# A change to a kernel

A Trainium2 kernel in raw Bass. Each change is traced through the code before it is run; then its result is given, and at the end why.

## The inputs

From the reference program:

~~~python
kernel_name = 'mk_adaln_attn_ffn_d2_seqx_r8_e5ac83'
~~~

The reference program's inputs, by name, type and shape:

~~~text
x: float32 [8, 128, 512]
itok_B_1_14: int32 [8]
itok_B_3_7: int32 [8]
itok_B_9_3973: int32 [8]
itok_Bx16_0_63: int32 [8, 16]
itok_B_207_1644: int32 [8]
L0_cond_weight: float32 [16, 512, 512]
L0_attn_Wq: float32 [512, 512]
L0_attn_Wk: float32 [512, 512]
L0_attn_Wv: float32 [512, 512]
L0_attn_Wo: float32 [512, 512]
L0_cond2_A: float32 [8, 512, 16]
L0_cond2_B: float32 [8, 16, 512]
L0_ffn_A_w: float32 [512, 512]
L0_ffn_B_w: float32 [512, 512]
L0_ffn_Wq_w: float32 [16, 512]
L0_ffn_keys: float32 [64, 16]
L1_cond_conv_w: float32 [1, 1, 5]
L1_attn_w_qkv: float32 [512, 6144]
L1_attn_w_o: float32 [4096, 512]
L1_cond2_Wq: float32 [4096, 512]
L1_cond2_Wk: float32 [1024, 512]
L1_cond2_Wv: float32 [1024, 512]
L1_cond2_Wo: float32 [512, 4096]
L1_cond2_q_norm_w: float32 [128]
L1_cond2_k_norm_w: float32 [128]
L1_cond2_k_cache: float32 [64, 32, 8, 128]
L1_cond2_v_cache: float32 [64, 32, 8, 128]
L1_ffn_gamma: float32 [512]
L1_ffn_beta: float32 [512]
L1_ffn_w1: float32 [512, 512]
L1_ffn_b1: float32 [512]
L1_ffn_w3: float32 [512, 512]
L1_ffn_b3: float32 [512]
~~~

## The kernel

This version passes the check below. Parts that the changes do not touch are left out, as marked.

~~~python
from contextlib import ExitStack
import numpy as np
import concourse.bass as bass
from concourse import mybir
ALU = mybir.AluOpType
ACT = mybir.ActivationFunctionType
AX = mybir.AxisListType.X
F32 = mybir.dt.float32
F32R = mybir.dt.float32r
BF16 = mybir.dt.bfloat16
I32 = mybir.dt.int32
P = 128
B = 8
D = 512
KT = D // P
# ... lines 16 to 21 left out
G, GH, HD = 8, 4, 128
ITEMS = G * B
# ... lines 24 to 28 left out
CHUNKS = CACHED // P
# ... lines 30 to 32 left out
MAGIC = 12582912.0
TWO_PI_HI, TWO_PI_MID, TWO_PI_LO = 6.28125, 0.0019354820251464844, -1.7484556025237907e-07
EPS_RMS, EPS_LN = 1e-6, 1e-5
# ... lines 36 to 52 left out
    inv = (1.0 / 10000.0 ** (np.arange(0, HD0, 2, dtype=np.float32) / HD0)).astype(np.float32)
# ... lines 54 to 69 left out
    root = np.sqrt(np.maximum(rel, 0).astype(np.float32))
    bias = slopes[None, :, None] * root[:, None, :]
    return np.where(rel[:, None, :] >= 0, bias, -NEG).astype(np.float32).reshape(P, G * GH * P)
class Chain:
    def __init__(self, eng, sem, n=0):
        self.eng, self.sem, self.n = eng, sem, n
    def at(self, n):
        self.n = n
    def mark(self, ins):
        ins.then_inc(self.sem, 1)
        self.n = self.n + 1
        return self.n
    def link(self, ins, after=None):
        n = self.mark(ins)
        self.eng.wait_ge(self.sem, n)
        if after:
            after(self.eng)
def wait(eng, sem, n):
    if not isinstance(n, int) or n > 0:
        eng.wait_ge(sem, n)
def pick(ap, i, n=1):
    return ap[:, bass.ds(i, n), :].rearrange("p a b -> p (a b)")
def heads(ap, n):
    return ap.rearrange("p (h d) -> p h d", h=n)
def build(nc, T):
    ctx = ExitStack()
    with ctx:
        def sb(name, shape, dt=F32):
            return ctx.enter_context(nc.sbuf_tensor(name, shape, dt))
        def sem(name):
            return ctx.enter_context(nc.semaphore(name))
        PS = ctx.enter_context(nc.psum_tensor("PS", [P, 8, 512], F32))
        def bank(k, n=512, a=0):
            return PS[:, k, a:a + n]
        consts = sb("consts", [P, NKEPT])
        x_res = sb("x_res", [P, B, D])
        identb = sb("identb", [P, P], BF16)
# ... lines 107 to 113 left out
        halves = sb("pool_constants", [P, 24])
# ... lines 115 to 117 left out
        rows = sb("rows", [P, G, B, CHUNKS], I32)
# ... lines 119 to 122 left out
        first, second, third = ExitStack(), ExitStack(), ExitStack()
        with first:
            def sb1(name, shape, dt=F32):
                return first.enter_context(nc.sbuf_tensor(name, shape, dt))
            arena = sb1("arena", [P, 30560])
        with second:
            def sb2(name, shape, dt=F32):
                return second.enter_context(nc.sbuf_tensor(name, shape, dt))
# ... lines 131 to 146 left out
        with third:
            def sb3(name, shape, dt=F32):
                return third.enter_context(nc.sbuf_tensor(name, shape, dt))
# ... lines 150 to 155 left out
        ident = cst["ident"]
        def area(a, n):
            return arena[:, a:a + n]
# ... lines 159 to 207 left out
        s_sc, s_max, s_pr = sem("scores0"), sem("max0"), sem("probs0")
# ... lines 209 to 211 left out
        s_dve0, s_msk = sem("dve_chain"), sem("layer0_masks")
# ... lines 213 to 222 left out
        counted = {"dve": 0, "pool": 0}
# ... lines 224 to 547 left out
            def normalise(b, j):
                n = QUADS * b + j
                dve.wait_ge(s_pr, n + 1)
                ch.link(dve.reciprocal(rinv[:, j % 4, :], rsum[:, j % 4, :]))
                dve.tensor_tensor(heads(prob[:, j % 4, :], 4), heads(prob[:, j % 4, :], 4),
                                  rinv[:, j % 4, :].unsqueeze(2).broadcast_to([P, 4, P]), ALU.mult).then_inc(s_pn, 1)
# ... lines 554 to 721 left out
        def act_layer0(act, gate, hi_of_gated, hi_of_weights1, hi_of_out_weights1, kv_copies1, q_head_copy, kT_copy1):
# ... lines 723 to 782 left out
            def cycle(b):
                more, after = b + 1 < B, b + 2 < B
# ... lines 785 to 883 left out
        a1_g, a1_xT, a1_xh, a1_xl = sem("a1_x_gated"), sem("a1_x_transposed"), sem("a1_x_hi"), sem("a1_x_lo")
# ... lines 885 to 897 left out
        acc2 = bigbuf.rearrange("p (b n) -> p b n", b=B)
        s_setup, s_row0, s_rope = sem("paged_inputs"), sem("cache_rows0"), sem("rope_tables")
        s_alibi = sem("alibi_loaded")
        s_chp = sem("pool_chain")
# ... lines 902 to 917 left out
        def pool_tables(pool):
# ... lines 919 to 933 left out
            for w in range(2):
# ... lines 935 to 937 left out
                src = angle0
                for part in (TWO_PI_HI, TWO_PI_MID, TWO_PI_LO):
                    ch.link(pool.tensor_scalar(part_a, aturn, -part, None, ALU.mult))
                    ch.link(pool.tensor_tensor(angle[:, w, :], part_a, src, ALU.add))
                    src = angle[:, w, :]
# ... lines 943 to 975 left out
        a2_q, a2_kv, a2_kcT = sem("a2_q"), sem("a2_kv"), sem("a2_cached_k_transposed")
# ... lines 977 to 980 left out
        a2_kch, a2_kcl = sem("a2_cached_k_hi"), sem("a2_cached_k_lo")
        a2_qT, a2_qTh, a2_qTl = sem("a2_q_transposed"), sem("a2_qT_hi"), sem("a2_qT_lo")
        a2_kT, a2_kTh, a2_kTl = sem("a2_k_transposed"), sem("a2_kT_hi"), sem("a2_kT_lo")
        a2_sc, a2_max, a2_ex = sem("a2_scores"), sem("a2_max"), sem("a2_exp")
# ... lines 985 to 987 left out
        a2_oh, a2_ol, a2_out, a2_acc = sem("a2_oT_hi"), sem("a2_oT_lo"), sem("a2_out"), sem("a2_added")
# ... lines 989 to 991 left out
        def pool_masks(pool):
            pool.wait_ge(a1_xT, B)
            for b in range(B):
                pool.tensor_scalar(keymask[:, b, 0:CACHED], cst["iota"], clen[:, b:b + 1], -NEG,
# ... lines 996 to 1006 stand in the diff
            for g in range(G):
                wait(sp, a1_wl, QPARTS * g)
                sp.dma_start(stage_qkv.rearrange("p t n -> p (t n)"),
                             T["wqkv1"][g, :, :, :].rearrange("p t n -> p (t n)")).then_inc(a1_w, 16)
                wait(sp, a1_wol, GH * g)
                sp.dma_start(stage_out.rearrange("p h n -> p (h n)"),
                             T["wo1"][g, :, :, :].rearrange("p h n -> p (h n)")).then_inc(a1_wo, 16)
# ... lines 1014 to 1019 stand in the diff
                wait(sp, a2_wl, QPARTS * g)
                sp.dma_start(stage_qkv.rearrange("p t n -> p (t n)"),
                             T["wqkv2"][g, :, :, :].rearrange("p t n -> p (t n)")).then_inc(a2_w, 16)
                wait(sp, a2_wol, GH * g)
# ... lines 1024 to 1032 stand in the diff
            return n // GH, n % GH
        X_BANK = 7, 6, 4, 5, 4, 6, 6, 7
# ... lines 1035 to 1037 left out
        def pe_attentions(pe):
# ... lines 1039 to 1051 left out
            def project_q_head(n, ks=range(KT)):
                u, r = unit_of(n)
                g, half = u // 2, u % 2
# ... lines 1055 to 1105 left out
            def project_out1(i):
                last = i == ITEMS - 1
# ... lines 1108 to 1119 left out
            def step1(i):
# ... lines 1121 to 1127 left out
                    turn_x(i - FROM_X)
                if i >= 1:
# ... lines 1130 to 1135 stand in the diff
                elif i == ITEMS - 3:
                    project_q(0, (0,))
# ... lines 1138 to 1155 left out
                elif i < 3:
                    project_q_head(2 * i + 3)
                elif n < ITEMS:
                    project_q_head(n, (3,))
                elif i == ITEMS - 3:
# ... lines 1161 to 1166 stand in the diff
                    pe.wait_ge(a1_ol, b + FROM_X)
                else:
                    wait(pe, a2_ol, b + FROM_X - ITEMS)
                    pe.wait_ge(a1_ol, ITEMS)
                for t in range(KT):
                    mm = pe.transpose(bank(6, P, t * P), x_res[:, b, t * P:(t + 1) * P], ident)
# ... lines 1173 to 1217 left out
            def scores(i):
# ... lines 1219 to 1221 left out
                for h in range(GH):
                    if h == 0:
                        wait(pe, a2_acc, i - 1)
                        if i == 0:
                            pe.wait_ge(a1_max, ITEMS)
                    if h == 2 and i == 0:
                        pe.wait_ge(a1_pTl, ITEMS)
# ... lines 1229 to 1234 stand in the diff
                        for c in range(2):
                            pe.matmul(bank(SCORE_BANK[h] + half, HALF), qT2[0][:, h, :],
                                      kT2[c][:, half * HALF:(half + 1) * HALF], start=(c == 0), stop=False)
                    for half in range(2):
                        mm = pe.matmul(bank(SCORE_BANK[h] + half, HALF), qT2[1][:, h, :],
                                       kT2[0][:, half * HALF:(half + 1) * HALF], start=False, stop=True)
# ... lines 1241 to 1269 left out
            def project_out(i):
                pe.wait_ge(a2_ol, i + 1)
                pe.wait_ge(a2_wol, GH * (i // B + 1))
                wait(pe, a2_acc, i)
                if i + 1 < ITEMS:
                    pe.wait_ge(a2_max, 4 * (i + 1) + 4)
                for h in range(GH):
                    for j, (a, c) in enumerate(PARTS):
                        mm = pe.matmul(bank(0), o2[a][:, h, :], w_out[c][:, h, :],
                                       start=(h == 0 and j == 0), stop=(h == GH - 1 and j == 2))
                mm.then_inc(a2_out, 1)
            def step(i):
# ... lines 1282 to 1294 left out
                more = i + 2 < ITEMS
# ... lines 1296 to 1301 left out
                if more:
                    project_q(i + 2, (0,) if new_weights else (2,))
                weigh(i, 1)
                if i + 1 < ITEMS:
# ... lines 1306 to 1322 stand in the diff
            def lo_of_gated(b):
                dve.wait_ge(a1_xh, b + 1)
                dve.tensor_tensor(x_lo[:, :, b, :], heads(bank(X_BANK[b]), KT), x_hi[:, :, b, :],
                                  ALU.subtract).then_inc(a1_xl, 1)
# ... lines 1327 to 1358 left out
            def lo_of_o1(i):
                dve.wait_ge(a1_oh, i + 1)
                dve.tensor_tensor(o2[1][:].rearrange("p h n -> p (h n)"), bank(6),
                                  o2[0][:].rearrange("p h n -> p (h n)"), ALU.subtract).then_inc(a1_ol, 1)
            def step1(i):
                g, b = group_of(i)
# ... lines 1365 to 1370 stand in the diff
                if i == 0:
# ... lines 1372 to 1406 left out
                        lo_of_out_weights1(g, h)
# ... lines 1408 to 1413 stand in the diff
            def lo_of_weights(g, t):
                dve.wait_ge(a2_wh, QPARTS * g + t + 1)
                a, b, k = (0, GH * HD, slice(t, t + 1)) if t < KT else (GH * HD, QKV, slice(0, KT))
                dve.tensor_tensor(w_qkv[1][:, k, a:b], stage_qkv[:, k, a:b], w_qkv[0][:, k, a:b],
                                  ALU.subtract).then_inc(a2_wl, 1)
# ... lines 1419 to 1422 left out
            def rotate_q(n):
# ... lines 1424 to 1426 left out
                src, tmp = heads(bank(7), GH), heads(swapped2[:, 0:GH * P], GH)
# ... lines 1428 to 1436 left out
            def rotate_k(n):
# ... lines 1438 to 1440 left out
                k, tmp = qk2[:, GH * P:], swapped2[:, GH * P:]
# ... lines 1442 to 1477 left out
            def normalise(i, h):
                dve.wait_ge(a2_ri, 2 * i + 1)
                dve.tensor_scalar(pr2[:, h, :], pr2[:, h, :], ri2[:, h:h + 1], None, ALU.mult).then_inc(a2_nd, 1)
# ... lines 1481 to 1486 left out
            def lo_of_o(i):
                dve.wait_ge(a2_oh, i + 1)
                dve.tensor_tensor(o2[1][:].rearrange("p h n -> p (h n)"), bank(6),
                                  o2[0][:].rearrange("p h n -> p (h n)"), ALU.subtract).then_inc(a2_ol, 1)
            def add(i):
                g, b = group_of(i)
                dve.wait_ge(a2_out, i + 1)
                if g == 0:
                    dve.tensor_copy(acc2[:, b, :], bank(0)).then_inc(a2_acc, 1)
                else:
                    dve.tensor_tensor(acc2[:, b, :], bank(0), acc2[:, b, :], ALU.add).then_inc(a2_acc, 1)
            def step(i):
# ... lines 1499 to 1504 stand in the diff
                    lo_of_o(i - 1)
                reciprocals(i, (0, 1))
                normalise(i, 0)
                normalise(i, 1)
# ... lines 1509 to 1511 left out
                if more:
                    rotate_q(i + 1)
                    rotate_k(i + 1)
                if i + ITEMS - FROM_X < B:
# ... lines 1516 to 1527 stand in the diff
                if more:
# ... lines 1529 to 1538 left out
                lo_of_probs(i, 3)
# ... lines 1540 to 1548 stand in the diff
            dve.wait_ge(s_rope, 1)
# ... lines 1550 to 1558 stand in the diff
                wait(act, a1_xT, b - 1)
                act.activation(hb[:, b % 2, :], x_res[:, b, :], ACT.Copy, scale=gate8[:, b:b + 1]).then_inc(a1_g, 1)
            def hi_of_gated(b):
                act.wait_ge(a1_xT, b + 1)
                act.activation(x_hi[:, :, b, :], heads(bank(X_BANK[b]), KT), ACT.Copy).then_inc(a1_xh, 1)
# ... lines 1564 to 1593 left out
            def exps1(i):
                act.wait_ge(a1_max, i + 1)
                for h in range(GH):
                    op = act.activation(pr1(i)[:, h * P:(h + 1) * P], pr1(i)[:, h * P:(h + 1) * P], ACT.Exp,
                                        bias=nm1[:, h:h + 1], scale=-1.0, accum_out=rs1[:, h:h + 1])
# ... lines 1599 to 1606 left out
            def step1(i):
# ... lines 1608 to 1623 left out
                    hi_of_cached_k(0)
# ... lines 1625 to 1630 stand in the diff
                if i in (1, 2):
# ... lines 1632 to 1648 left out
                elif i < 3:
                    q_head_copy(2 * i + 3)
                elif i + 1 + GH < ITEMS:
                    q_head_copy(i + 1 + GH)
                if i == ITEMS - 3:
# ... lines 1654 to 1659 stand in the diff
            def hi_of_weights(g, t):
# ... lines 1661 to 1711 left out
            def normalise(i, h):
                act.wait_ge(a2_ri, 2 * i + 2)
                act.activation(pr2[:, h, :], pr2[:, h, :], ACT.Copy, scale=ri2[:, h:h + 1]).then_inc(a2_na, 1)
# ... lines 1715 to 1720 left out
            def hi_of_o(i):
                act.wait_ge(a2_pv, NC * (i + 1))
                if i:
                    act.wait_ge(a2_out, i)
                else:
                    act.wait_ge(a1_out, ITEMS)
                act.activation(o2[0][:].rearrange("p h n -> p (h n)"), bank(6), ACT.Copy).then_inc(a2_oh, 1)
            def step(i):
                g, b = group_of(i)
                more, after = i + 1 < ITEMS, i + 2 < ITEMS
# ... lines 1731 to 1736 left out
                if more:
                    k_squares(i + 1)
# ... lines 1739 to 1744 stand in the diff
                    hi_of_x(i + ITEMS - FROM_X)
                hi_of_probs(i, 0)
                hi_of_probs(i, 1)
# ... lines 1748 to 1753 stand in the diff
                    hi_of_out_weights(g, 0)
                    hi_of_out_weights(g, 1)
                hi_of_probs(i, 2)
                if more:
# ... lines 1758 to 1764 left out
                    hi_of_out_weights(g, 3)
# ... lines 1766 to 1779 stand in the diff
                g, b = group_of(n)
                wait(pool, a2_kcT, n)
                for c in range(CHUNKS):
                    pool.indirect_dma_start(out=kcache[:, c, :], out_offset=None, in_=T["kcache"],
                                            in_offset=bass.IndirectOffsetOnAxis(ap=rows[:, g, b, c:c + 1], axis=0)
# ... lines 1785 to 1792 left out
            def lo_of_cached_v(n):
                pool.wait_ge(a2_vch, n + 1)
                pool.tensor_tensor(vc2[1][:].rearrange("p c d -> p (c d)"), vcache[:].rearrange("p c d -> p (c d)"),
                                   vc2[0][:].rearrange("p c d -> p (c d)"), ALU.subtract).then_inc(a2_vcl, 1)
            def factors(n):
                pool.wait_ge(a2_sqq, n + 1)
                pool.wait_ge(a2_sqk, n + 1)
# ... lines 1800 to 1805 stand in the diff
            load_values(0)
            factors(0)
            load_keys(1)
            for i in range(ITEMS):
                lo_of_cached_v(i)
                if i + 1 < ITEMS:
                    load_values(i + 1)
# ... lines 1813 to 1990 stand in the diff
                sp.dma_start(T["out"][bass.ds(b, 1), :, :].rearrange("b s d -> s b d"),
                             x_res[:, bass.ds(b, 1), :]).then_inc(s_store, 16)
            sp.wait_ge(s_store, 16 * B)
        block = ctx.enter_context(nc.Block())
        @block.sync
# ... lines 1996 to 2021 stand in the diff
    arrays = layout({k: np.asarray(v) for k, v in inputs.items()})
    nc = bacc.Bacc("TRN2", target_bir_lowering=False, num_devices=1)
    T = {k: nc.dram_tensor(f"in_{k}", a.shape, mybir.dt.from_np(a.dtype), kind="ExternalInput").ap()
         for k, a in arrays.items()}
    T["out"] = nc.dram_tensor("out_x", (B, P, D), F32, kind="ExternalOutput").ap()
# ... lines 2027 to 2065 left out
~~~

## The check

Each version is built for the chip and then run in the instruction-level simulator with its race detector on. The run must end, and the outputs must be finite and agree with the reference within bounds. A version can fail by a data race, a semaphore race, a deadlock, NaN or inf, wrong values, a read of memory that it has not written, or a refusal by the build. The simulator fills memory that was never written with NaN and refuses most reads of bytes that still belong to an earlier tile.

## Change 1, to the kernel above

~~~diff
--- before.py
+++ after.py
@@ -996,11 +996,40 @@
                                    ALU.is_ge, ALU.mult).then_inc(a2_mask, 1)
                 pool.memset(keymask[:, b, CACHED:NKEY], 0.0).then_inc(a2_mask, 1)
         ALIBI_PART = G * GH // 2
+        UNITS_Q = 2 * KT
+        unit_rows = [area(20480 + D * s, D) for s in range(2)]
+        unit_q16 = [area(21504 + D // 2 * s, D // 2).bitcast(BF16) for s in range(2)]
+        unit_T16 = [area(22016 + D // 2 * s, D // 2).bitcast(BF16) for s in range(2)]
+        unit_step, unit_inv = area(30208, UNITS_Q), area(30208 + UNITS_Q, UNITS_Q)
+        wT_kept = nc.dram_tensor("quantised_weights", [P, 2, KT, D], BF16).ap()
+        step_kept = nc.dram_tensor("weight_steps", [UNITS_Q * P], F32).ap()
+        UNIT_ITEM = [10 + 8 * (n // 2) + 2 * (n % 2) for n in range(UNITS_Q)]
+        s_wn, s_wst = sem("quant_weights_loaded"), sem("quant_weights_kept")
+        s_sc, s_qa, s_qc = sem("row_steps"), sem("rows_scaled"), sem("rows_clamped")
+        s_hq, s_hT, s_hTc = sem("rows_quantised"), sem("quantised_transposed"), sem("quantisedT_copied")
+        s_lin, s_dr, s_act, s_gelu = sem("linear"), sem("linear1_read"), sem("gelu_input"), sem("gelu")
+        s_ev, s_dq, s_fin = sem("linear2_scaled"), sem("linear2_dequantised"), sem("sequence_done")
+        s_var, s_ln, s_fi = sem("variances"), sem("rows_normalised"), sem("quant_inputs_loaded")
+        def hbank(k, half=0):
+            return bank(k).bitcast(BF16)[:, half * D:(half + 1) * D]
         def sp_attentions(sp):
             def table(part):
                 h = part * ALIBI_PART
                 sp.dma_start(alibi[:, h:h + ALIBI_PART, :].rearrange("p h n -> p (h n)"),
                              T["alibi"][:, h * P:(h + ALIBI_PART) * P]).then_inc(s_alibi, 16)
+            def load_units(first):
+                if first == 0:
+                    sp.wait_ge(a1_xT, B)
+                for n in (first, first + 1):
+                    wait(sp, s_hq, n - 1)
+                    t = n % KT
+                    sp.dma_start(unit_rows[n % 2], T["w3" if n >= KT else "w1"][t * P:(t + 1) * P, :]).then_inc(s_wn, 16)
+            def keep_units(first):
+                for n in (first, first + 1):
+                    sp.wait_ge(s_hTc, n + 1)
+                    t = n % KT
+                    sp.dma_start(wT_kept[:, n // KT, :, t * P:(t + 1) * P],
+                                 unit_T16[n % 2].rearrange("p (k n) -> p k n", k=KT)).then_inc(s_wst, 16)
             sp.wait_ge(s_prec, 3)
             table(0)
             sp.wait_ge(s_ymm, B)
@@ -1014,6 +1043,12 @@
                 if g == 0:
                     sp.wait_ge(s_x2, B)
                     table(1)
+                if 3 <= g < 7:
+                    keep_units(2 * g - 6)
+                if 2 <= g < 6:
+                    load_units(2 * g - 4)
+            sp.wait_ge(s_sc, UNITS_Q)
+            sp.dma_start(step_kept.rearrange("(n p) -> p n", p=P), unit_step, allow_slow_non_contiguous=True).then_inc(s_wst, 16)
             sp.wait_ge(a1_wl, QPARTS * G)
             sp.wait_ge(a1_wol, GH * G)
             for g in range(G):
@@ -1024,9 +1059,31 @@
                 sp.dma_start(stage_out.rearrange("p h n -> p (h n)"),
                              T["wo2"][g, :, :, :].rearrange("p h n -> p (h n)")).then_inc(a2_wo, 16)
             sp.wait_ge(a2_wl, QPARTS * G)
+            sp.wait_ge(s_wst, 16 * (UNITS_Q + 1))
+            sp.dma_start(wT16.rearrange("p w t n -> p (w t n)"),
+                         wT_kept.rearrange("p w t n -> p (w t n)")).then_inc(s_fi, 16)
+            sp.dma_start(wrow.rearrange("p w n -> p (w n)"), step_kept.partition_broadcast(P)).then_inc(s_fi, 16)
             sp.wait_ge(a2_wol, GH * G)
-            for w, name in enumerate(("w1", "w3")):
-                sp.dma_start(wnat[w], T[name].rearrange("(t p) n -> p t n", p=P)).then_inc(s_fi, 16)
+            for w, (bias, ln) in enumerate((("b1", "gamma"), ("b3", "beta"))):
+                sp.dma_start(lnrow[:, w, :], T[ln].partition_broadcast(P)).then_inc(s_fi, 16)
+                sp.dma_start(brow[:, w, :], T[bias].partition_broadcast(P)).then_inc(s_fi, 16)
+        wT16 = area(0, KT * D).bitcast(BF16).rearrange("p (w t n) -> p w t n", w=2, t=KT)
+        wrow = area(2048, 2 * D).rearrange("p (w n) -> p w n", w=2)
+        brow = area(3072, 2 * D).rearrange("p (w n) -> p w n", w=2)
+        lnrow = area(4096, 2 * D).rearrange("p (w n) -> p w n", w=2)
+        XT_TILE = B * P
+        h16 = [area(5120 + XT_TILE * w, D // 2).bitcast(BF16) for w in range(2)]
+        hT16 = [area(5120 + XT_TILE * (2 + w), D // 2).bitcast(BF16) for w in range(2)]
+        stats, mv = area(9216, 6 * B).rearrange("p (b n) -> p b n", b=B), area(9264, 2 * B).rearrange("p (b n) -> p b n", b=B)
+        var, rstd, magic = area(9280, B), area(9288, B), area(9296, 2)
+        qstep, qinv = area(9304, 2 * B), area(9320, 2 * B)
+        idle = area(9336, 1)
+        LAST = ITEMS - B
+        ORDER = [(0, 0), (1, 0)]
+        for _b in range(2, B - 2):
+            ORDER += [(_b - 2, 1), (_b, 0)]
+        ORDER += [(4, 1), (6, 0), (5, 1), (6, 1), (7, 0), (7, 1)]
+        NTH = {bw: n + UNITS_Q for n, bw in enumerate(ORDER)}
         qT1 = qT1a, qT1b
         PARTS = (0, 0), (0, 1), (1, 0)
         def unit_of(n):
@@ -1130,6 +1187,8 @@
                     project_out1(i - 1)
                 if i == 1:
                     turn_gated(B - 1)
+                if i - 2 in UNIT_ITEM:
+                    turn_unit(UNIT_ITEM.index(i - 2))
                 n = i + 1 + GH
                 if 3 <= i and n < ITEMS:
                     project_q_head(n, (0,))
@@ -1161,6 +1220,12 @@
                     project_q(0, (3,))
                 elif i == ITEMS - 1:
                     project_q(1)
+            def turn_unit(n):
+                pe.wait_ge(s_hq, n + 1)
+                wait(pe, s_hTc, n)
+                for k in range(KT):
+                    mm = pe.transpose(hbank(7)[:, k * P:(k + 1) * P], unit_q16[n % 2][:, k * P:(k + 1) * P], identb[:])
+                mm.then_inc(s_hT, 1)
             def turn_x(b):
                 pe.wait_ge(a1_acc, ITEMS - B + b + 1)
                 if b + FROM_X < ITEMS:
@@ -1229,6 +1294,11 @@
                         pe.wait_ge(a1_acc, ITEMS - 1)
                     if h == 0 and i == 1:
                         pe.wait_ge(a1_acc, ITEMS)
+                    if h == 0 and i > LAST + 2:
+                        pe.wait_ge(s_dr, i - LAST - 2)
+                    if h == 1 and i > LAST + 2:
+                        pe.wait_ge(s_hTc, NTH[i - LAST - 3, 0] + 1)
+                        wait(pe, s_ev, i - LAST - 4)
                     if h == GH - 1:
                         pe.wait_ge(a2_max, 4 * i + 1)
                     for half in range(2):
@@ -1306,17 +1376,65 @@
                     turn_k(i + 1)
                 turn_probs(i, 3)
                 turn_probs(i, 4)
+                b = i - LAST
+                if b >= 4:
+                    turn_hidden(b - 4, 1, i)
+                if b >= 2:
+                    turn_hidden(b - 2, 0, i)
                 if more:
                     project_q(i + 2, (1, 2, 3) if new_weights else (3,))
                 weigh(i, 2)
+                if b >= 4:
+                    linear(b - 4, 1, 2, i)
                 weigh(i, 3)
+                if b >= 2:
+                    linear(b - 2, 0, 0, i)
                 weigh(i, 4)
+            def turn_hidden(b, w, i=None, bk=3):
+                n = NTH[b, w]
+                pe.wait_ge(s_hq, n + 1)
+                if i is not None and i + 1 < ITEMS:
+                    pe.wait_ge(a2_kcl, i + 2)
+                else:
+                    pe.wait_ge(a2_max, 4 * ITEMS)
+                if i is None:
+                    pe.wait_ge(s_hTc, n)
+                for k in range(KT):
+                    mm = pe.transpose(hbank(bk, w)[:, k * P:(k + 1) * P], h16[w][:, k * P:(k + 1) * P], identb[:])
+                mm.then_inc(s_hT, 1)
+            def linear(b, w, bk, i=None):
+                pe.wait_ge(s_hTc, NTH[b, w] + 1)
+                pe.wait_ge(s_fi, 16 * 2)
+                if i is not None and w == 0:
+                    pe.wait_ge(a2_acc, i)
+                elif i is not None and i + 1 < ITEMS:
+                    pe.wait_ge(a2_kTl, i + 2)
+                for k in range(KT):
+                    mm = pe.matmul(bank(bk), hT16[w][:, k * P:(k + 1) * P], wT16[:, w, k, :],
+                                   start=(k == 0), stop=(k == KT - 1))
+                mm.then_inc(s_lin, 1)
+            def quantised_end():
+                turn_hidden(4, 1)
+                linear(4, 1, 2)
+                project_out(ITEMS - 1)
+                turn_hidden(6, 0, bk=1)
+                linear(6, 0, 7)
+                turn_hidden(5, 1)
+                linear(5, 1, 4)
+                turn_hidden(6, 1)
+                linear(6, 1, 5)
+                turn_hidden(7, 0, bk=1)
+                pe.wait_ge(s_ev, 5)
+                linear(7, 0, 2)
+                turn_hidden(7, 1)
+                pe.wait_ge(s_dr, 7)
+                linear(7, 1, 7)
             ffn_out, last_conv = pe_layer0(pe, turn_gated, project_q_head, project_kv1, turn_k1)
             for i in range(ITEMS):
                 step1(i)
             for i in range(ITEMS):
                 step(i)
-            project_out(ITEMS - 1)
+            quantised_end()
         def dve_attentions(dve):
             ch = Chain(dve, s_ch2)
             hh = HD // 2
@@ -1365,6 +1483,10 @@
                 softmax_max1(i)
                 if i == 1:
                     lo_of_gated(B - 1)
+                if i in UNIT_ITEM:
+                    unit_steps(UNIT_ITEM.index(i))
+                if i - 1 in UNIT_ITEM:
+                    quantise_unit(UNIT_ITEM.index(i - 1))
                 if i >= FROM_X:
                     lo_of_x(i - FROM_X)
                 normalise1(i)
@@ -1408,6 +1530,23 @@
                 lo_of_o1(i)
                 if i == 0:
                     gate_ready(B - 1)
+            def row_steps(step, inv, rows):
+                ch.link(dve.tensor_reduce(step, rows, AX, ALU.max, apply_absolute_value=True))
+                ch.link(dve.tensor_scalar(step, step, 1.0 / 127.0, 1e-8, ALU.mult, ALU.max))
+                dve.reciprocal(inv, step).then_inc(s_sc, 1)
+            def quantise(n, dst, rows, inv):
+                dve.wait_ge(s_sc, n + 1)
+                ch.link(dve.tensor_scalar(rows, rows, inv, MAGIC, ALU.mult, ALU.add))
+                ch.link(dve.tensor_scalar(rows, rows, MAGIC + 127.0, MAGIC - 127.0, ALU.min, ALU.max))
+                dve.tensor_scalar(dst, rows, MAGIC, None, ALU.subtract).then_inc(s_hq, 1)
+            def unit_steps(n):
+                dve.wait_ge(s_wn, 16 * (n + 1))
+                row_steps(unit_step[:, n:n + 1], unit_inv[:, n:n + 1], unit_rows[n % 2])
+            def quantise_unit(n):
+                if n == 0:
+                    dve.wait_ge(s_rope, 1)
+                wait(dve, s_hT, n - 1)
+                quantise(n, unit_q16[n % 2], unit_rows[n % 2], unit_inv[:, n:n + 1])
             def lo_of_x(b):
                 dve.wait_ge(a2_xh, b + 1)
                 dve.tensor_tensor(x_lo[:, :, b, :], heads(bank(6), KT), x_hi[:, :, b, :], ALU.subtract).then_inc(a2_xl, 1)
@@ -1499,6 +1638,11 @@
                 g, b = group_of(i)
                 more = i + 1 < ITEMS
                 new_weights, new_out = b == B - 2 and g < G - 1, b == 0
+                q = i - LAST
+                if q >= 2:
+                    hidden_steps(q - 2, 0)
+                if q >= 4:
+                    clamp(q - 4, 1)
                 for h in range(GH):
                     row_max(i, h)
                 if i:
@@ -1516,12 +1660,18 @@
                     lo_of_x(i + ITEMS - FROM_X)
                 lo_of_probs(i, 0)
                 lo_of_probs(i, 1)
+                if q >= 2:
+                    clamp(q - 2, 0)
                 if more:
                     lo_of_own_v(i + 1)
                     lo_of_cached_k(i + 1)
                     norm_k(i + 1)
                 if i:
                     add(i - 1)
+                if q >= 1:
+                    variance(q - 1)
+                if q >= 5:
+                    add_hidden(q - 5)
                 if new_weights:
                     lo_of_weights(g + 1, 0)
                     lo_of_weights(g + 1, 1)
@@ -1540,9 +1690,84 @@
                 if new_out:
                     lo_of_out_weights(g, 2)
                     lo_of_out_weights(g, 3)
+                if q >= 3:
+                    hidden_steps(q - 3, 1)
                 lo_of_probs(i, 4)
                 if new_weights:
                     lo_of_weights(g + 1, 4)
+                if q >= 2:
+                    dequantise1(q - 2, 0)
+            def variance(b):
+                if b == 0:
+                    dve.wait_ge(a2_kv, LAST + 2)
+                    ch.mark(dve.memset(magic[:, 0:1], MAGIC))
+                    ch.mark(dve.memset(magic[:, 1:2], -MAGIC))
+                dve.wait_ge(a2_acc, LAST + b + 1)
+                ch.link(dve.bn_stats(stats[:, b, :], acc2[:, b, :]))
+                ch.link(dve.bn_aggr(mv[:, b, :], stats[:, b, :]))
+                dve.tensor_scalar(var[:, b:b + 1], mv[:, b, 1:2], EPS_LN, None, ALU.add).then_inc(s_var, 1)
+            def hidden_steps(b, w):
+                n = NTH[b, w] - UNITS_Q
+                if w == 0 and b < B - 1:
+                    dve.wait_ge(s_ln, b + 1)
+                elif w == 1:
+                    dve.wait_ge(s_gelu, b + 1)
+                row_steps(qstep[:, n:n + 1], qinv[:, n:n + 1], acc2[:, b, :])
+            def clamp(b, w):
+                dve.wait_ge(s_qa, NTH[b, w] - UNITS_Q + 1)
+                dve.tensor_scalar(acc2[:, b, :], acc2[:, b, :], MAGIC + 127.0, MAGIC - 127.0, ALU.min,
+                                  ALU.max).then_inc(s_qc, 1)
+            def quantise_hidden(b, w):
+                n = NTH[b, w] - UNITS_Q
+                dve.wait_ge(s_hT, NTH[b - 1, w] + 1)
+                quantise(NTH[b, w], h16[w], acc2[:, b, :], qinv[:, n:n + 1])
+            def dequantise1(b, bk):
+                n = NTH[b, 0] - UNITS_Q
+                dve.wait_ge(s_lin, n + 1)
+                dve.wait_ge(s_fi, 16 * 6)
+                dve.scalar_tensor_tensor(out=acc2[:, b, :], in0=bank(bk), scalar=qstep[:, n:n + 1], in1=wrow[:, 0, :],
+                                         op0=ALU.mult, op1=ALU.mult).then_inc(s_dr, 1)
+                dve.wait_ge(s_dr, b + 1)
+                dve.tensor_tensor(acc2[:, b, :], acc2[:, b, :], brow[:, 0, :], ALU.add).then_inc(s_act, 1)
+            def dequantise2(b, bk):
+                n = NTH[b, 1] - UNITS_Q
+                dve.wait_ge(s_lin, n + 1)
+                ch.link(dve.scalar_tensor_tensor(out=acc2[:, b, :], in0=bank(bk), scalar=qstep[:, n:n + 1],
+                                                 in1=wrow[:, 1, :], op0=ALU.mult, op1=ALU.mult))
+                ch.link(dve.tensor_tensor(acc2[:, b, :], acc2[:, b, :], brow[:, 1, :], ALU.add))
+                dve.tensor_tensor(x_res[:, b, :], acc2[:, b, :], x_res[:, b, :], ALU.add).then_inc(s_fin, 1)
+            def add_hidden(b):
+                dve.wait_ge(s_dq, b + 1)
+                dve.tensor_tensor(x_res[:, b, :], acc2[:, b, :], x_res[:, b, :], ALU.add).then_inc(s_fin, 1)
+            def normalise_last(b):
+                rows = acc2[:, b, :]
+                dve.wait_ge(s_ln, b + 1)
+                ch.link(dve.tensor_scalar(rows, rows, mv[:, b, 0:1], rstd[:, b:b + 1], ALU.subtract, ALU.mult))
+                ch.link(dve.tensor_tensor(rows, rows, lnrow[:, 0, :], ALU.mult))
+                ch.link(dve.tensor_tensor(rows, rows, lnrow[:, 1, :], ALU.add))
+            def quantised_end():
+                lo_of_o(ITEMS - 1)
+                hidden_steps(6, 0)
+                clamp(4, 1)
+                hidden_steps(5, 1)
+                clamp(6, 0)
+                add(ITEMS - 1)
+                variance(7)
+                clamp(5, 1)
+                add_hidden(3)
+                dequantise1(6, 7)
+                normalise_last(7)
+                hidden_steps(6, 1)
+                quantise_hidden(6, 1)
+                hidden_steps(7, 0)
+                quantise_hidden(7, 0)
+                add_hidden(4)
+                dequantise1(7, 2)
+                add_hidden(5)
+                hidden_steps(7, 1)
+                quantise_hidden(7, 1)
+                add_hidden(6)
+                dequantise2(7, 7)
             chain0, add_ffn, gate_input, gate_ready = dve_layer0(dve, lo_of_gated, lo_of_weights1, lo_of_out_weights1, lo_of_v1)
             for i in range(ITEMS):
                 step1(i)
@@ -1550,9 +1775,7 @@
             dve.wait_ge(a2_mask, 2 * B)
             for i in range(ITEMS):
                 step(i)
-            lo_of_o(ITEMS - 1)
-            add(ITEMS - 1)
-            counted["dve"] = chain0.n
+            quantised_end()
         def act_attentions(act):
             def gate(b):
                 act.wait_ge(s_g8, b + 1)
@@ -1625,6 +1848,8 @@
                 hi_of_probs1(i)
                 if i + 1 < ITEMS:
                     kT_copy1(i + 1)
+                if i - 2 in UNIT_ITEM:
+                    unit_copy(UNIT_ITEM.index(i - 2))
                 if i == ITEMS - 1:
                     hi_of_q(0)
                     hi_of_own_k(0)
@@ -1654,6 +1879,13 @@
                     q_squares(0)
                 if i == ITEMS - 1:
                     q_squares(1)
+            def unit_copy(n):
+                act.wait_ge(s_hT, n + 1)
+                if n == 0:
+                    act.wait_ge(s_rope, 1)
+                elif n >= 2:
+                    act.wait_ge(s_wst, 16 * (n - n % 2))
+                act.activation(unit_T16[n % 2], hbank(7), ACT.Copy).then_inc(s_hTc, 1)
             def hi_of_x(b):
                 act.wait_ge(a2_xT, b + 1)
                 act.activation(x_hi[:, :, b, :], heads(bank(6), KT), ACT.Copy).then_inc(a2_xh, 1)
@@ -1739,6 +1971,11 @@
                     hi_of_own_v(i + 1)
                 normalise(i, 2)
                 normalise(i, 3)
+                q = i - LAST
+                if q >= 4:
+                    to_bf16(q - 4, 1)
+                if q >= 2:
+                    scale_hidden(q - 2, 0)
                 if more:
                     hi_of_cached_k(i + 1)
                 if i + ITEMS - FROM_X < B:
@@ -1748,6 +1985,8 @@
                 if new_weights:
                     hi_of_weights(g + 1, 0)
                     hi_of_weights(g + 1, 1)
+                if q >= 2:
+                    to_bf16(q - 2, 0)
                 if more:
                     hi_of_q(i + 1)
                 if new_out:
@@ -1766,14 +2005,66 @@
                 hi_of_probs(i, 4)
                 if new_weights:
                     hi_of_weights(g + 1, 4)
+                if q >= 4:
+                    hidden_copy(q - 4, 1)
+                if q >= 2:
+                    hidden_copy(q - 2, 0)
+                if q >= 3:
+                    scale_hidden(q - 3, 1)
+                if q >= 4:
+                    scale_linear2(q - 4, 2)
                 if after:
                     q_squares(i + 2)
+                if q >= 2:
+                    gelu(q - 2)
+                    if more:
+                        act.activation(idle, qinv[:, 0:1], ACT.Exp)
+            def scale_hidden(b, w):
+                n = NTH[b, w] - UNITS_Q
+                act.wait_ge(s_sc, NTH[b, w] + 1)
+                act.activation(acc2[:, b, :], acc2[:, b, :], ACT.Identity, bias=magic[:, 0:1],
+                               scale=qinv[:, n:n + 1]).then_inc(s_qa, 1)
+            def to_bf16(b, w):
+                act.wait_ge(s_qc, NTH[b, w] - UNITS_Q + 1)
+                if b:
+                    act.wait_ge(s_hT, NTH[b - 1, w] + 1)
+                act.activation(h16[w], acc2[:, b, :], ACT.Identity, bias=magic[:, 1:2]).then_inc(s_hq, 1)
+            def hidden_copy(b, w, bk=3):
+                act.wait_ge(s_hT, NTH[b, w] + 1)
+                if b:
+                    act.wait_ge(s_lin, NTH[b - 1, w] - UNITS_Q + 1)
+                act.activation(hT16[w], hbank(bk, w), ACT.Copy).then_inc(s_hTc, 1)
+            def gelu(b):
+                act.wait_ge(s_act, b + 1)
+                act.activation(acc2[:, b, :], acc2[:, b, :], ACT.Gelu).then_inc(s_gelu, 1)
+            def scale_linear2(b, bk):
+                n = NTH[b, 1] - UNITS_Q
+                act.wait_ge(s_lin, n + 1)
+                act.activation(acc2[:, b, :], bank(bk), ACT.Copy, scale=qstep[:, n:n + 1]).then_inc(s_ev, 1)
+            def quantised_end():
+                hi_of_o(ITEMS - 1)
+                to_bf16(4, 1)
+                scale_hidden(6, 0)
+                hidden_copy(4, 1)
+                scale_hidden(5, 1)
+                scale_linear2(4, 2)
+                to_bf16(6, 0)
+                hidden_copy(6, 0, 1)
+                to_bf16(5, 1)
+                hidden_copy(5, 1)
+                scale_linear2(5, 4)
+                gelu(6)
+                hidden_copy(6, 1)
+                scale_linear2(6, 5)
+                hidden_copy(7, 0, 1)
+                gelu(7)
+                hidden_copy(7, 1)
             gate_exp = act_layer0(act, gate, hi_of_gated, hi_of_weights1, hi_of_out_weights1, kv_copies1, q_head_copy, kT_copy1)
             for i in range(ITEMS):
                 step1(i)
             for i in range(ITEMS):
                 step(i)
-            hi_of_o(ITEMS - 1)
+            quantised_end()
         def pool_paged(pool):
             ch = Chain(pool, s_chp, counted["pool"])
             def load_keys(n):
@@ -1800,6 +2091,22 @@
                 wait(pool, a2_kr, n)
                 ch.link(pool.tensor_tensor(rtm[:, 0:5], ssq[:, 0:5], halves[:, 0:5], ALU.add))
                 pool.tensor_tensor(rs5[:, 0:5], rtm[:, 0:5], halves[:, 8:13], ALU.pow).then_inc(a2_root, 1)
+            def root(b):
+                pool.wait_ge(s_var, b + 1)
+                return pool.tensor_tensor(rstd[:, b:b + 1], var[:, b:b + 1], halves[:, 8:9], ALU.pow)
+            def layer_norm(b):
+                rows = acc2[:, b, :]
+                ch.link(root(b))
+                if b == 0:
+                    pool.wait_ge(s_fi, 16 * 6)
+                ch.link(pool.tensor_scalar(rows, rows, mv[:, b, 0:1], rstd[:, b:b + 1], ALU.subtract, ALU.mult))
+                ch.link(pool.tensor_tensor(rows, rows, lnrow[:, 0, :], ALU.mult))
+                pool.tensor_tensor(rows, rows, lnrow[:, 1, :], ALU.add).then_inc(s_ln, 1)
+            def dequantise2(b):
+                rows = acc2[:, b, :]
+                pool.wait_ge(s_ev, b + 1)
+                ch.link(pool.tensor_tensor(rows, rows, wrow[:, 1, :], ALU.mult))
+                pool.tensor_tensor(rows, rows, brow[:, 1, :], ALU.add).then_inc(s_dq, 1)
             pool.wait_ge(a1_acc, ITEMS - B)
             load_keys(0)
             pool.wait_ge(a1_sc, ITEMS)
@@ -1813,178 +2120,15 @@
                     factors(i + 1)
                 if i + 2 < ITEMS:
                     load_keys(i + 2)
-            counted["pool"] = ch.n
-        wnat = [area(a, KT * D).rearrange("p (t n) -> p t n", t=KT) for a in (0, 3072)]
-        wq16 = area(5120, KT * D // 2).bitcast(BF16).rearrange("p (t n) -> p t n", t=KT)
-        wT16 = area(6144, KT * D).bitcast(BF16).rearrange("p (w t n) -> p w t n", w=2, t=KT)
-        wrow = area(8192, 2 * D).rearrange("p (w n) -> p w n", w=2)
-        brow = area(9216, 2 * D).rearrange("p (w n) -> p w n", w=2)
-        lnrow = area(10240, 2 * D).rearrange("p (w n) -> p w n", w=2)
-        wtmp = area(11264, D)
-        wsc = area(11776, 16)
-        diag = area(11792, P)
-        ones = area(11920, P)
-        hn = area(12048, 2 * D).rearrange("p (s n) -> p s n", s=2)
-        hg = area(13072, 2 * D).rearrange("p (s n) -> p s n", s=2)
-        h16 = area(14096, D).bitcast(BF16).rearrange("p (s n) -> p s n", s=2)
-        hT16 = area(14608, D).bitcast(BF16).rearrange("p (s n) -> p s n", s=2)
-        hsc = area(15120, 4).rearrange("p (s n) -> p s n", s=2)
-        stats = area(15136, 6 * B).rearrange("p (b n) -> p b n", b=B)
-        mv = area(15184, 2 * B).rearrange("p (b n) -> p b n", b=B)
-        var, rstd = (area(15200 + 8 * i, B) for i in range(2))
-        s_fi, s_brow = sem("quant_weights_loaded"), sem("quant_rows_loaded")
-        s_wd, s_wq, s_wqT, s_wqTc, s_wr = (sem("scale_diagonal"), sem("weights_quantised"), sem("weights_transposed"),
-                                           sem("weightsT_copied"), sem("weight_scales_spread"))
-        s_lin, s_hq, s_hT, s_hTc, s_act, s_gelu = (sem("linear"), sem("hidden_quantised"), sem("hidden_transposed"),
-                                                   sem("hiddenT_copied"), sem("gelu_input"), sem("gelu"))
-        s_var, s_rstd, s_nm, s_ln = sem("variances"), sem("ln_factors"), sem("rows_normalised"), sem("rows_scaled")
-        s_fin = sem("sequence_done")
-        def sp_quant_inputs(sp):
-            sp.wait_ge(a2_acc, ITEMS)
-            for w, (bias, ln) in enumerate((("b1", "gamma"), ("b3", "beta"))):
-                sp.dma_start(lnrow[:, w, :], T[ln].partition_broadcast(P)).then_inc(s_brow, 16)
-                sp.dma_start(brow[:, w, :], T[bias].partition_broadcast(P)).then_inc(s_brow, 16)
-        def hbank(k):
-            return bank(k).bitcast(BF16)[:, 0:D]
-        def pe_quant(pe):
-            pe.wait_ge(a2_acc, ITEMS)
-            for w in range(2):
-                for t in range(KT):
-                    n = KT * w + t
-                    pe.wait_ge(s_wd, n + 1)
-                    pe.matmul(bank(w, P, t * P), ones, diag, start=True, stop=True).then_inc(s_wr, 1)
-                    pe.wait_ge(s_wq, n + 1)
-                    if n >= 2:
-                        pe.wait_ge(s_wqTc, n - 1)
-                    for k in range(KT):
-                        mm = pe.transpose(hbank(2 + t % 2)[:, k * P:(k + 1) * P],
-                                          wq16[:, t, k * P:(k + 1) * P], identb[:])
-                    mm.then_inc(s_wqT, 1)
-            def linear(pair, w, par):
-                n = 4 * pair + 2 * w + par
-                pe.wait_ge(s_hq, n + 1)
-                for k in range(KT):
-                    mm = pe.transpose(hbank(2 * w + par)[:, k * P:(k + 1) * P], h16[:, par, k * P:(k + 1) * P], identb[:])
-                mm.then_inc(s_hT, 1)
-                pe.wait_ge(s_hTc, n + 1)
-                for k in range(KT):
-                    mm = pe.matmul(bank(4 + 2 * w + par), hT16[:, par, k * P:(k + 1) * P], wT16[:, w, k, :],
-                                   start=(k == 0), stop=(k == KT - 1))
-                mm.then_inc(s_lin, 1)
-            pe.wait_ge(s_wqTc, 2 * KT)
-            pe.wait_ge(s_wcopy, 2)
-            for pair in range(0, B // 2):
-                for w in range(2):
-                    for par in range(2):
-                        linear(pair, w, par)
-        s_wcopy = sem("weight_scales_copied")
-        def dve_quant(dve):
-            ch = Chain(dve, s_dve0, counted["dve"])
-            def quantise(dst, src, per_step, tmp):
-                ch.link(dve.tensor_scalar(tmp, src, per_step, MAGIC, ALU.mult, ALU.add))
-                ch.link(dve.tensor_scalar(tmp, tmp, MAGIC, 127.0, ALU.subtract, ALU.min))
-                return dve.tensor_scalar(dst, tmp, -127.0, None, ALU.max)
-            def scale(dst, src):
-                ch.link(dve.tensor_reduce(dst, src, AX, ALU.max, apply_absolute_value=True))
-                ch.link(dve.tensor_scalar(dst, dst, 1.0 / 127.0, 1e-8, ALU.mult, ALU.max))
-            dve.wait_ge(a2_acc, ITEMS)
-            ch.mark(dve.memset(ones, 1.0))
-            for b in range(B):
-                op = dve.bn_stats(stats[:, b, :], acc2[:, b, :])
-                ch.link(op) if b == B - 1 else ch.mark(op)
-            for b in range(B):
-                op = dve.bn_aggr(mv[:, b, :], stats[:, b, :])
-                ch.link(op) if b == B - 1 else ch.mark(op)
-            dve.tensor_copy(var, mv[:, :, 1]).then_inc(s_var, 1)
-            dve.wait_ge(s_fi, 16 * 2)
-            for w in range(2):
-                scale(wsc[:, 8 * w:8 * w + KT], wnat[w])
-                ch.link(dve.reciprocal(wsc[:, 8 * w + KT:8 * w + 2 * KT], wsc[:, 8 * w:8 * w + KT]))
-                for t in range(KT):
-                    n = KT * w + t
-                    step = wsc[:, 8 * w + t:8 * w + t + 1]
-                    if n:
-                        dve.wait_ge(s_wr, n)
-                    dve.tensor_scalar(diag, ident, step, None, ALU.mult).then_inc(s_wd, 1)
-                    if n >= KT:
-                        dve.wait_ge(s_wqT, n - KT + 1)
-                    quantise(wq16[:, t, :], wnat[w][:, t, :], wsc[:, 8 * w + KT + t:8 * w + KT + t + 1],
-                             wtmp).then_inc(s_wq, 1)
-                    dve.wait_ge(s_wq, n + 1)
-                dve.wait_ge(s_wr, KT * (w + 1))
-                dve.tensor_copy(wrow[:, w, :], bank(w)).then_inc(s_wcopy, 1)
-            def normalise(b, par):
-                dve.tensor_scalar(hn[:, par, :], pick(acc2, b), mv[:, bass.ds(b, 1), 0], rstd[:, bass.ds(b, 1)],
-                                  ALU.subtract, ALU.mult).then_inc(s_nm, 1)
-            def hidden_quantise(pair, w, par, rows):
-                scale(hsc[:, par, 0:1], rows)
-                ch.link(dve.reciprocal(hsc[:, par, 1:2], hsc[:, par, 0:1]))
-                quantise(h16[:, par, :], rows, hsc[:, par, 1:2], rows).then_inc(s_hq, 1)
-                dve.wait_ge(s_hq, 4 * pair + 2 * w + par + 1)
-            def dequantise(pair, w, par):
-                dve.wait_ge(s_lin, 4 * pair + 2 * w + par + 1)
-                ch.link(dve.scalar_tensor_tensor(out=hg[:, par, :], in0=bank(4 + 2 * w + par), scalar=hsc[:, par, 0:1],
-                                                 in1=wrow[:, w, :], op0=ALU.mult, op1=ALU.mult))
-                return dve.tensor_tensor(hg[:, par, :], hg[:, par, :], brow[:, w, :], ALU.add)
-            PER = 2 * (2 * 5 + 3)
-            def pair_of(pair, last=False):
-                for par in range(2):
-                    dve.wait_ge(s_ln, 2 * pair + par + 1)
-                    hidden_quantise(pair, 0, par, hn[:, par, :])
-                if not last:
-                    for par in range(2):
-                        normalise(2 * pair + 2 + par, par)
-                for par in range(2):
-                    dequantise(pair, 0, par).then_inc(s_act, 1)
-                for par in range(2):
-                    dve.wait_ge(s_gelu, 2 * pair + par + 1)
-                    hidden_quantise(pair, 1, par, hg[:, par, :])
-                for par in range(2):
-                    ch.link(dequantise(pair, 1, par))
-                    dve.tensor_tensor(pick(x_res, 2 * pair + par), hg[:, par, :], pick(x_res, 2 * pair + par),
-                                      ALU.add).then_inc(s_fin, 1)
-                    dve.wait_ge(s_fin, 2 * pair + par + 1)
-            dve.wait_ge(s_brow, 16 * 4)
-            dve.wait_ge(s_wcopy, 2)
-            dve.wait_ge(s_rstd, 1)
-            normalise(0, 0)
-            normalise(1, 1)
-            start = ch.n
-            for pair in range(0, B // 2 - 1):
-                ch.at(start + pair * PER)
-                pair_of(pair)
-            ch.at(start + (B // 2 - 1) * PER)
-            pair_of(B // 2 - 1, last=True)
-        def act_quant(act):
-            for n in range(2 * KT):
-                act.wait_ge(s_wqT, n + 1)
-                act.activation(wT16[:, n // KT, :, (n % KT) * P:(n % KT + 1) * P],
-                               hbank(2 + n % 2).rearrange("p (k n) -> p k n", k=KT), ACT.Copy).then_inc(s_wqTc, 1)
-            def hT_copy(pair, w, par):
-                act.wait_ge(s_hT, 4 * pair + 2 * w + par + 1)
-                act.activation(hT16[:, par, :], hbank(2 * w + par), ACT.Copy).then_inc(s_hTc, 1)
-            for pair in range(0, B // 2):
-                for par in range(2):
-                    hT_copy(pair, 0, par)
-                for par in range(2):
-                    act.wait_ge(s_act, 2 * pair + par + 1)
-                    act.activation(hg[:, par, :], hg[:, par, :], ACT.Gelu).then_inc(s_gelu, 1)
-                for par in range(2):
-                    hT_copy(pair, 1, par)
-        def pool_quant(pool):
-            ch = Chain(pool, s_chp, counted["pool"])
-            pool.wait_ge(s_var, 1)
-            ch.link(pool.tensor_tensor(var, var, halves[:, 16:24], ALU.add))
-            pool.tensor_tensor(rstd, var, halves[:, 8:16], ALU.pow).then_inc(s_rstd, 1)
-            pool.wait_ge(s_brow, 16 * 4)
-            start = ch.n
-            for pair in range(0, B // 2):
-                for par in range(2):
-                    b = 2 * pair + par
-                    ch.at(start + b)
-                    pool.wait_ge(s_nm, b + 1)
-                    ch.link(pool.tensor_tensor(hn[:, par, :], hn[:, par, :], lnrow[:, 0, :], ALU.mult))
-                    pool.tensor_tensor(hn[:, par, :], hn[:, par, :], lnrow[:, 1, :], ALU.add).then_inc(s_ln, 1)
+                q = i - LAST
+                if q >= 1:
+                    layer_norm(q - 1)
+                if q >= 4:
+                    dequantise2(q - 4)
+            dequantise2(4)
+            root(7).then_inc(s_ln, 1)
+            dequantise2(5)
+            dequantise2(6)
         def sp_store(sp):
             for b in range(0, B):
                 sp.wait_ge(s_fin, b + 1)
@@ -1996,26 +2140,21 @@
         def _(sp):
             sp_layer0(sp)
             sp_attentions(sp)
-            sp_quant_inputs(sp)
             sp_store(sp)
         @block.tensor
         def _(pe):
             pe_attentions(pe)
-            pe_quant(pe)
         @block.vector
         def _(dve):
             dve_attentions(dve)
-            dve_quant(dve)
         @block.scalar
         def _(act):
             act_attentions(act)
-            act_quant(act)
         @block.gpsimd
         def _(pool):
             pool_tables(pool)
             pool_masks(pool)
             pool_paged(pool)
-            pool_quant(pool)
 def kernel(**inputs):
     import concourse.bacc as bacc
     from concourse.bass_utils import run_bass_kernel_spmd
~~~

### Trace

**Step 1. The hunks, in order.**
- Setup names: `unit_rows`, `unit_q16`, `unit_T16`, `unit_step`, `unit_inv` in the arena from 20480 and 30208; DRAM `wT_kept` and `step_kept`; new semaphores, with `s_sc` bound to `sem("row_steps")`.
- SP: `load_units`, `keep_units`, the store of `step_kept`, then six loads on `s_fi`.
- Arena names from 0 to 9337; `ORDER` and `NTH`.
- PE: `turn_unit` in bank 7, extra waits in `scores`, `turn_hidden` in bank 3, `linear` in banks 2 and 0, and `quantised_end`.
- DVE: `row_steps`, `quantise`, the unit calls in `step1`, the hidden work in `step`, and `quantised_end`.
- ACT: `unit_copy`, `scale_hidden`, `to_bf16`, `hidden_copy`, `gelu`, `scale_linear2`, and `quantised_end`.
- Pool: `layer_norm`, `dequantise2` and `root`.
- The whole separate quantised phase and its calls are removed.

**Step 2. Unit schedule.** `UNIT_ITEM` is 10, 12, 18, 20, 26, 28, 34, 36. `load_units(0)` is issued in the SP loop at g=2 and `keep_units(0)` at g=3. The latter waits for `s_hTc` 2, which comes at item 14 (12+2). `load_units(2)` waits for `s_hq` 1 and 2, which come at items 11 and 13. Unit 2 is wanted at item 18. Unit 7 is copied at item 38, and `keep_units(6)` stands at g=6. No cycle shows in the printed lines.

**Step 3. `unit_T16` reuse.** Is slot 0 overwritten while its DMA still reads it? For n=2, ACT waits for `16 * (n - n % 2)` = 32. Only `keep_units(0)` can have issued DMAs by then, because `keep_units(2)` waits for `s_hTc` 3. So 32 means that both DMAs are complete. The reuse is ordered.

**Step 4. `s_wn`.** `load_units(0)` issues units 0 and 1 with no wait between them, since `wait(sp, s_hq, n - 1)` gives -1 and 0. `unit_steps(0)` waits for 16. The Trainium skill's DMA page states that two DMAs in flight on one semaphore can fill each other's count, since the engines finish independently. On the chip, 16 may therefore be a mixture. This is a possible early pass. Whether the detector treats two transfers of one issuing queue as unordered is not shown.

**Step 5. `s_fi`.** `linear` waits for `16 * 2` while SP may have issued four further loads on the same semaphore; only `a2_wol` stands between them. The shape is the same as in step 4: possible, and later in the run.

**Step 6. The name `s_sc`.** An earlier line of `build`, at the same indentation, reads `s_sc, s_max, s_pr = sem("scores0"), sem("max0"), sem("probs0")`. The change binds `s_sc` again, also in `build`, to `sem("row_steps")`. Do the layer 0 functions keep the old object? They are nested functions, as `act_layer0` and the layer 0 `normalise` show; the latter takes `s_pr` by closure. The engine bodies run under `block`, after every assignment in `build`. A closure reads the variable's last value, so any layer 0 use of `s_sc` now means `row_steps`. `act_layer0`'s signature passes no semaphore. The layer 0 lines that increment `s_sc` are left out. The semaphore's name, and its neighbour's count `n = QUADS * b + j` with `s_pr` at `n + 1`, give one increment or more per score group, so at least B = 8 in all.

Inside layer 0 nothing breaks, since its increments and waits moved together. Every later wait is then short by that offset.

**Step 7. Unit waits under the offset.** `quantise(0)` waits for `s_sc` 1, already met in layer 0. The reciprocal that it should follow was issued by DVE one item earlier, with linked DVE work between them, so a difference is unlikely to show there. SP's `s_sc` 8 is also met early, but SP has already waited for `s_hTc` 8 in `keep_units(6)`. That implies the linked `unit_step` writes, so the store of `step_kept` is still ordered.

**Step 8. `scale_hidden(b, 0)`.** At i = LAST+2 = 58 ACT waits for `NTH[0,0] + 1` = 9. The semaphore holds at least 8+8 = 16, so this wait holds nothing. Is there another line? ACT's `normalise(i, 3)` just before it waits for `a2_ri` 2i+2. DVE issues `reciprocals(i, ...)` after `hidden_steps(q - 2, 0)`, and DVE's queue is FIFO. That path still puts the reduction ahead, so this half does not expose the fault.

**Step 9. `scale_hidden(b, 1)`.** Take i = 59, q = 3, b = 0. `NTH[0,1]` is 8+2 = 10, so ACT waits for 11, and the semaphore holds at least 16 whether or not DVE has run `hidden_steps(0, 1)`.

DVE runs `hidden_steps(q - 3, 1)` late in its step, just before `lo_of_probs(i, 4)`. It waits for `s_gelu` 1, which ACT gave at the end of step 58. It reads `acc2[:, 0, :]` in `tensor_reduce` and writes `qinv[:, 2:3]`.

ACT reaches `scale_hidden(0, 1)` after `hi_of_probs(i, 4)` and `hidden_copy(1, 0)`. It writes `acc2[:, 0, :]` in place and reads `qinv[:, 2:3]`.

Does `hidden_copy(1, 0)` give the order? It waits for `s_hT`, from `turn_hidden(1, 0, i)` on PE. PE waits there for `s_hq` and `a2_kcl` i+2, and `lo_of_cached_k(i + 1)` stands earlier in DVE's step than `hidden_steps(q - 3, 1)`. Its `s_lin` wait is for `linear(0, 0)`, of step 58. None of these comes after the new DVE work. The ACT write and the DVE read of the same 512 columns have only the spent `s_sc` wait between them.

**Step 10. The same in later trips.** At q = 4, `scale_hidden(1, 1)` waits for `NTH[1,1] + 1` = 13, below 16 again. The highest wait is 24 against at least 16 plus the hidden increments so far, so the waits stay at least eight counts slack. `qinv` may also be read before it is written; that is a consequence of the same missing order.

**Step 11. Other new operands, briefly.** `hbank` transposes write bf16 from a bf16 input, legal for TensorE. Pool's new operands are `acc2`, `wrow`, `brow`, `lnrow`, `mv`, `rstd`, `var` and `halves`, all SBUF. In `linear` the K=128, N=512 output fits one bank. The removed phase's `s_dve0` and `s_chp` counts have no remaining user in the printed lines.

**Step 12. Weighing.** The rebinding of `s_sc` makes the ACT wait in `scale_hidden(b, 1)` empty, so ACT's in-place write of `acc2` and read of `qinv` are unordered with DVE's `row_steps`. This follows on every schedule once layer 0 has raised the semaphore. The shared counts of `s_wn` and `s_fi` are possible semaphore faults and come earlier, but depend on how transfers of one queue are treated. The forecast is a data race on `acc2` and `qinv`, with the semaphore race second.

Verdict before the run: it fails with a data race (chance of passing: 5 in 100).

### Result

The version failed with a semaphore race.

~~~text
SemaphoreRace: DVE (I-17177) waits for semaphore $236 quant_weights_loaded >= 16, which can be met by SP (I-220) (incremented it to 16) and also by SP (I-221) (incremented it to 32): on hardware the wait may pass after either.
~~~

## Trying a fix

Step 4 found this: the loads that raise `quant_weights_loaded` to 16 and 32 are units 0 and 1, and DVE waits for 16. SP must await each load before the next. Steps 5 and 6 name two more slips, mended too: `s_fi` and the rebound `s_sc`.

~~~diff
--- before.py
+++ after.py
@@ -1006,5 +1006,5 @@
         UNIT_ITEM = [10 + 8 * (n // 2) + 2 * (n % 2) for n in range(UNITS_Q)]
         s_wn, s_wst = sem("quant_weights_loaded"), sem("quant_weights_kept")
-        s_sc, s_qa, s_qc = sem("row_steps"), sem("rows_scaled"), sem("rows_clamped")
+        s_rowstep, s_qa, s_qc = sem("row_steps"), sem("rows_scaled"), sem("rows_clamped")
         s_hq, s_hT, s_hTc = sem("rows_quantised"), sem("quantised_transposed"), sem("quantisedT_copied")
         s_lin, s_dr, s_act, s_gelu = sem("linear"), sem("linear1_read"), sem("gelu_input"), sem("gelu")
@@ -1023,4 +1023,5 @@
                 for n in (first, first + 1):
                     wait(sp, s_hq, n - 1)
+                    wait(sp, s_wn, 16 * n)
                     t = n % KT
                     sp.dma_start(unit_rows[n % 2], T["w3" if n >= KT else "w1"][t * P:(t + 1) * P, :]).then_inc(s_wn, 16)
@@ -1048,5 +1049,5 @@
                 if 2 <= g < 6:
                     load_units(2 * g - 4)
-            sp.wait_ge(s_sc, UNITS_Q)
+            sp.wait_ge(s_rowstep, UNITS_Q)
             sp.dma_start(step_kept.rearrange("(n p) -> p n", p=P), unit_step, allow_slow_non_contiguous=True).then_inc(s_wst, 16)
             sp.wait_ge(a1_wl, QPARTS * G)
@@ -1065,4 +1066,5 @@
             sp.dma_start(wrow.rearrange("p w n -> p (w n)"), step_kept.partition_broadcast(P)).then_inc(s_fi, 16)
             sp.wait_ge(a2_wol, GH * G)
+            sp.wait_ge(s_fi, 16 * 2)
             for w, (bias, ln) in enumerate((("b1", "gamma"), ("b3", "beta"))):
                 sp.dma_start(lnrow[:, w, :], T[ln].partition_broadcast(P)).then_inc(s_fi, 16)
@@ -1534,7 +1536,7 @@
                 ch.link(dve.tensor_reduce(step, rows, AX, ALU.max, apply_absolute_value=True))
                 ch.link(dve.tensor_scalar(step, step, 1.0 / 127.0, 1e-8, ALU.mult, ALU.max))
-                dve.reciprocal(inv, step).then_inc(s_sc, 1)
+                dve.reciprocal(inv, step).then_inc(s_rowstep, 1)
             def quantise(n, dst, rows, inv):
-                dve.wait_ge(s_sc, n + 1)
+                dve.wait_ge(s_rowstep, n + 1)
                 ch.link(dve.tensor_scalar(rows, rows, inv, MAGIC, ALU.mult, ALU.add))
                 ch.link(dve.tensor_scalar(rows, rows, MAGIC + 127.0, MAGIC - 127.0, ALU.min, ALU.max))
@@ -2022,5 +2024,5 @@
             def scale_hidden(b, w):
                 n = NTH[b, w] - UNITS_Q
-                act.wait_ge(s_sc, NTH[b, w] + 1)
+                act.wait_ge(s_rowstep, NTH[b, w] + 1)
                 act.activation(acc2[:, b, :], acc2[:, b, :], ACT.Identity, bias=magic[:, 0:1],
                                scale=qinv[:, n:n + 1]).then_inc(s_qa, 1)
~~~

Each unit's increment now follows those counted before it, and the four later row loads follow the first two on `s_fi`. The row steps count from zero, and DVE's order of `hidden_steps` matches `ORDER`, so the restored waits can be met. No semaphore is added, and SP's new waits depend only on DMAs already issued. The main risk is a second fault in the shared banks or arena ranges, whose other users are partly left out. Chance of passing: 62 in 100.

The patched version failed with a data race.

~~~text
PsumBankConflict: PSUM bank conflict (core 0): Activation READ(PS) and the earlier PE WRITE(PS) both use PSUM bank 3, partitions 0-31, and nothing orders them: the earlier instruction is PE instruction #11001 and engine Activation is only synchronized with PE instructions through #10997. Two engines may not access one 2048-byte PSUM bank within the same 32-partition quadrant at the same time, reads included and whether or not their bytes overlap (here partitions 0-127 on PE and 0-127 on Activation): the bank is one single-ported RAM per partition and the hardware does not arbitrate. On trn2 the NEFF runs to completion and NRT reports TRAINIUM_NC_ERROR_TYPE_PSUM_COLLISION (NRT_EXEC_COMPLETED_WITH_ERR, code 1004), a colliding read can return corrupted data and a colliding Activation or DVE write is mostly dropped; measured for every pairing of a PE write, an Activation read or write and a DVE read or write in one block, clean across quadrants and across banks. Order the two with a semaphore wait, or put them on different banks. (neuron-cc's scheduler fences such pairs, in a pass concou
~~~

### A second try, on top of the first

The semaphore race is gone; a collision that it hid now shows. Activation reads PSUM bank 3, ordered after PE only through #10997, while PE's #11001 writes that bank. In `step`, PE issues `turn_hidden(b - 4, 1, i)` and then `turn_hidden(b - 2, 0, i)`, each with four transposes into a half of bank 3; four is also the distance between the two numbers. `hidden_copy(q - 4, 1)` waits only for the first group's `s_hT` count, `NTH[q - 4, 1] + 1`, so its read can meet the second group's writes. Separate halves do not help, since the bank is one RAM per partition. The read must follow the last transpose of both groups. Waiting on ACT suits this: PE's second group needs no copy of the first. In `quantised_end`, `turn_hidden` already waits for `s_hTc`.

~~~diff
--- before.py
+++ after.py
@@ -2009,4 +2009,5 @@
                     hi_of_weights(g + 1, 4)
                 if q >= 4:
+                    act.wait_ge(s_hT, NTH[q - 2, 0] + 1)
                     hidden_copy(q - 4, 1)
                 if q >= 2:
~~~

`NTH[q - 2, 0]` is one above `NTH[q - 4, 1]` for q from 4 to 7, so both groups are finished before either copy reads bank 3. ACT has already issued the `to_bf16` that the second group needs, and the next copy waited for this same count, so no cycle is added. The next `scores` waits for `s_hTc` before it takes the bank again. A further collision or arena overlap in left-out lines remains the risk. Chance of passing: 72 in 100.

The patched version passed the check.

The run confirms the ACT wait before `hidden_copy(q - 4, 1)`; nothing was run on a chip. Both faults are cured. SP's wait gives up the overlap of a pair's unit loads; DVE could await the pair's total instead. No run tested the `s_fi` or `s_sc` hunks alone. "Steps 5 and 6 name two more slips" is false of `s_fi`: Pool's `layer_norm(0)` awaits all six loads before `linear` can run. "The read must follow the last transpose of both groups" is too strict: PE could instead hold the second group until the first is copied, as `quantised_end` does. That `scores` retakes bank 3 rests on left-out lines.

## Why change 1 failed

The rule is in the message and in the Trainium skill's page on DMA: a transfer posts its 16 as separate +1 writes from up to 16 engines, so with two in flight on one semaphore, 16 may be a mixture. Before the change DVE waited once, for `16 * 2`, the total of both weight loads.

The second fault's rule is in its message and in the Trainium skill's page on PSUM: two engines may not access one bank within the same 32-partition quadrant at the same time, even at disjoint columns. A count that covers one half's transposes therefore does not protect a read while the other half is written. The removed phase gave each pair of `w` and `par` its own bank, through `hbank(2 * w + par)`.

A chip could be harmed by the first fault too: `tensor_reduce` could read partitions of `unit_rows[0]` that have not landed and give wrong row steps. How often is not run. By the second, the copy into `hT16` could get wrong values.

The trace in hindsight. Step 4 found the place, then left it with "Whether the detector treats two transfers of one issuing queue as unordered is not shown". The DMA page settles that for the chip: completion is not FIFO per issuing engine. The later pairs have the same fault: the wait on `s_hq` between their loads does not await the load of the pair's first unit. Step 12 then ranked it below the `s_sc` clash, although it comes at item 10 of the `step1` loop and the `acc2` conflict not before item 59 of the later `step` loop. The earlier fault should have led.

No step found the collision. Step 1 notes `turn_hidden` in bank 3, and step 11 checks the dtype of the `hbank` transposes, but neither asks who reads one half while PE writes the other.

The name clash of steps 6 to 10 is a real defect: `s_sc` is bound twice in `build`. The patched version gives the row steps a name of their own. The data race that the trace forecast was not seen in a run, and its count rests on layer 0 increments that are not printed.

Step 5's `s_fi` fault does not hold on the printed lines. `linear(0, 0)` first waits for `s_hTc`, whose chain runs back through `to_bf16(0, 0)`, `clamp(0, 0)` and DVE's wait for `s_ln` to Pool's `layer_norm(0)`, which waits for `16 * 6`, so all six loads have landed by then. SP's added wait for `16 * 2` in the patched version is more order than needed.

Step 10's "highest wait is 24" is that of `quantise_hidden(7, 1)` on DVE, not of `scale_hidden`: its last call is (5, 1), where `NTH` is 20 and the wait is 21.

To carry over. When a change issues two DMAs on one semaphore, and the second is ordered neither after the first one's increment nor after the consumer's wait, that wait for the first one's share is a fault even on a single issuing queue, unless another wait already orders the consumer after the first; check that each wait names a total that only the complete set in flight can reach. Rank such a fault by the moment of its first wait. When two groups share one PSUM bank by halves, check each read against the other group's writes as well.
